# A change to a kernel

A Trainium2 kernel in Tile for eight cores. Each change is traced through the code before it is run; then its result is given, and at the end why.

## The inputs

From the reference program:

~~~python
kernel_name = 'mk_adj_preln_d2_adj_512_702b9b'
_drawn_inputs = setup_float32
def setup_float32(seed: int = 0):
    np.random.seed(seed)
    _w = jnp.asarray
    def _rec_inputs():
        import jax
        import jax.numpy as jnp
        _gk = jax.random.key(0)
        x = -0.0002928 + 1 * jax.random.normal(jax.random.fold_in(_gk, 1), (4096, 512), jnp.float32)
        _w = (1.0 + jnp.arange(4096, dtype=jnp.float32)) ** -0.5
        _w = _w / _w.mean()
        _pij = jnp.clip(0.00195312 * _w[:, None] * _w[None, :], 0.0, 1.0)
        _a = jax.random.uniform(jax.random.fold_in(_gk, 2), (4096, 4096)) < _pij
        _af = _a.astype(jnp.float32)
        adj = _af
        return x, adj
    x, adj = _rec_inputs()
    def _L0_gnn_setup():
        import jax, jax.numpy as jnp
        import numpy as np
        N = 8192
        D_IN = 512
        D_OUT = 512
        NEG_BIG = -9000000000000000.0
        key = jax.random.key(0)
        kx, ka, kw, kb, kn, ke = jax.random.split(key, 6)
        x = jax.random.normal(kx, (N, D_IN), dtype=jnp.float32)
        adj = (jax.random.uniform(ka, (N, N)) > 0.9).astype(jnp.float32)
        stdv = 1.0 / np.sqrt(D_OUT)
        weight = jax.random.uniform(kw, (D_IN, D_OUT), minval=-stdv, maxval=stdv, dtype=jnp.float32)
        bias = jax.random.uniform(kb, (D_OUT,), minval=-stdv, maxval=stdv, dtype=jnp.float32)
        node_w = jax.random.uniform(kn, (D_IN, 1), minval=-1.0, maxval=1.0, dtype=jnp.float32)
        stdv_e = 1.0 / np.sqrt(D_IN)
        edge_w = jax.random.uniform(ke, (D_IN, D_IN), minval=-stdv_e, maxval=stdv_e, dtype=jnp.float32)
        return {'x': x, 'adj': adj, 'weight': weight, 'bias': bias, 'node_w': node_w, 'edge_w': edge_w}
    _L0_gnn_all = _L0_gnn_setup()
    _L0_gnn_in = {k: v for k, v in _L0_gnn_all.items() if k in ('weight', 'bias', 'node_w', 'edge_w', )}
    del _L0_gnn_all
    def _L1_gnn_setup():
        import jax, jax.numpy as jnp
        import numpy as np
        key = jax.random.key(0)
        k1, k2, k3 = jax.random.split(key, 3)
        N, D_in, D_out = (8192, 512, 512)
        features = jax.random.normal(k1, (N, D_in), dtype=jnp.float32)
        adj = jax.random.uniform(k2, (N, N), dtype=jnp.float32)
        limit = float(np.sqrt(6.0 / (D_in + D_out)))
        weight = jax.random.uniform(k3, (D_in, D_out), dtype=jnp.float32, minval=-limit, maxval=limit)
        return {'features': features, 'adj': adj, 'weight': weight}
    _L1_gnn_all = _L1_gnn_setup()
    _L1_gnn_in = {k: v for k, v in _L1_gnn_all.items() if k in ('weight', )}
    del _L1_gnn_all
    return {
        "x": x,
        "adj": adj,
        "L0_gnn_weight": _L0_gnn_in["weight"],
        "L0_gnn_bias": _L0_gnn_in["bias"],
        "L0_gnn_node_w": _L0_gnn_in["node_w"],
        "L0_gnn_edge_w": _L0_gnn_in["edge_w"],
        "L1_gnn_weight": _L1_gnn_in["weight"],
    }
def setup_float32(seed=0):
    import zlib
    import numpy as np
    out = dict(_drawn_inputs(seed))
    spreads = {}
    factors = {'L0_gnn_weight': 29.767, 'L0_gnn_node_w': 28.863, 'L0_gnn_edge_w': 35.327}
    for name, (base, spread) in spreads.items():
        noise = np.random.default_rng([zlib.crc32(name.encode()), seed]).standard_normal(out[name].shape)
        drawn = base * np.exp(spread * noise) if base else spread * noise
        out[name] = jnp.asarray(drawn.astype(out[name].dtype))
    for name, factor in factors.items():
        out[name] = (out[name] * factor).astype(out[name].dtype)
    return out
def setup_inputs():
    return {k: jnp.asarray(v).astype(jnp.bfloat16) for k, v in setup_float32(0).items()}
~~~

## The kernel

This version passes the check below.

~~~python
from contextlib import ExitStack
from concourse import mybir
BF = mybir.dt.bfloat16
F32 = mybir.dt.float32
I32 = mybir.dt.int32
PE = mybir.EngineType.PE
ALU = mybir.AluOpType
ACT = mybir.ActivationFunctionType
AX = mybir.AxisListType
ALL = [list(range(8))]
def input_shard_spec():
    cores = ("core_a", "core_b", "hbm")
    return {"x": (cores, None), "adj": (cores, None)}
def kernel(tc, ins, outs):
    with ExitStack() as ctx:
        _kernel(ctx, tc, ins, outs[0])
def _kernel(ctx, tc, ins, out):
    nc = tc.nc
    x, adj = ins["x"], ins["adj"]
    w0, b0 = ins["L0_gnn_weight"], ins["L0_gnn_bias"]
    nw, ew, w1 = ins["L0_gnn_node_w"], ins["L0_gnn_edge_w"], ins["L1_gnn_weight"]
    big = ctx.enter_context(tc.sbuf_pool(name="big", bufs=1))
    wk = ctx.enter_context(tc.sbuf_pool(name="wk", bufs=1))
    ps = ctx.enter_context(tc.psum_pool(name="ps", bufs=1))
    ctx.enter_context(tc.manual_schedule(engines={PE, mybir.EngineType.Activation, mybir.EngineType.DVE, mybir.EngineType.SP}))
    g1 = [big.tile([128, 2, 8, 512], BF, name=f"g1_{b}") for b in range(2)]
    g2 = [big.tile([128, 8, 512], BF, name=f"g2_{t}") for t in range(4)]
    lg_all = big.tile([128, 8, 4], F32, name="lg_all")
    adjT = [big.tile([128, 16, 4, 32], F32, name=f"adjT{t}") for t in range(4)]
    adjn = [big.tile([128, 4, 1024], BF, name=f"adjn{t}") for t in range(4)]
    xt = [big.tile([128, 512], BF, name=f"xt{t}") for t in range(4)]
    x1s = [big.tile([128, 512], F32, name=f"x1_{t}") for t in range(4)]
    hhT = [big.tile([128, 4, 128], BF, name=f"hhT{t}") for t in range(4)]
    nwb = big.tile([128, 512], BF, name="nwb")
    bb = big.tile([128, 512], BF, name="bb")
    idf = big.tile([128, 128], F32, name="idf")
    sel = big.tile([128, 4, 32], F32, name="sel")
    grp = big.tile([128, 4], F32, name="grp")
    ones = big.tile([128, 128], F32, name="ones")
    eps = big.tile([128, 1], F32, name="eps")
    lg = big.tile([128, 4], F32, name="lg")
    att = big.tile([128, 4], F32, name="att")
    nd = big.tile([128, 64], F32, name="nd")
    rsum = [big.tile([128, 4], F32, name=f"rsum{t}") for t in range(4)]
    def piece(t):
        return g1[t // 2][:, t % 2]
    def wload(w, nm, *deps):
        t = wk.tile([128, 2, 2, 512], BF, name=nm, tag="w", bufs=2)
        after(nc.sync.dma_start(out=t[:], in_=w.rearrange("(kb p e) n -> p kb e n", p=128, e=2)), *deps)
        return t
    def after(later, *insts):
        for i in insts:
            tc.add_manual_dep(later.ins, i.ins.name, mybir.DependencyInfo(
                mybir.DependencyClass.Sync, mybir.DependencyReason.DATA), reason="order of use")
        return later
    adjr = adj.rearrange("(b g i e) j -> b e i g j", g=4, i=32, e=2)
    def adj_load(t, *insts):
        for q in range(4):
            after(nc.sync.dma_start(out=adjn[t][q * 32:(q + 1) * 32],
                                    in_=adjr[t // 2, t % 2][:, :, q * 1024:(q + 1) * 1024]), *insts)
    xr = x.rearrange("(b p e) f -> b e p f", p=128, e=2)
    for t in range(4):
        nc.sync.dma_start(out=xt[t][:], in_=xr[t // 2, t % 2])
        if t == 1:
            ewt = wload(ew, "ewt")
    adj_load(0)
    zero = wk.tile([128, 1024], F32, name="mk", tag="mk", bufs=6)
    nc.vector.memset(zero[:, 0:256], 0.0)
    nc.vector.memset(eps[:], 1e-5)
    nc.scalar.activation(nd[:, 0:1], eps[:], ACT.Sqrt)
    nc.gpsimd.memset(idf[:], 0.0)
    nc.gpsimd.affine_select(out=idf[:], in_=idf[:], compare_op=ALU.not_equal, fill=1.0, base=0,
                            pattern=[[-1, 128]], channel_multiplier=1)
    nc.gpsimd.memset(ones[:], 1.0)
    warm = ps.tile([128, 512], F32, name="warm", tag="acc", bufs=3)
    for i in range(9):
        nc.tensor.matmul(warm[:], zero[:].bitcast(BF)[:, 0:128], zero[:].bitcast(BF)[:, 0:512], start=True, stop=True)
    def stats(src):
        st = wk.tile([128, 6], F32, name="st", tag="st", bufs=4)
        mv = wk.tile([128, 2], F32, name="mv", tag="mv", bufs=6)
        rs = wk.tile([128, 2], F32, name="rs", tag="rs", bufs=6)
        nc.vector.bn_stats(st[:], src)
        nc.vector.bn_aggr(mv[:], st[:])
        nc.scalar.activation(rs[:, 1:2], mv[:, 1:2], ACT.Sqrt, bias=eps[:], scale=1.0)
        return mv, rs
    def normed(src, mv, rs):
        nc.vector.reciprocal(rs[:, 0:1], rs[:, 1:2])
        n = wk.tile([128, 512], BF, name="n", tag="n", bufs=2)
        nc.vector.tensor_scalar(n[:], src, mv[:, 0:1], rs[:, 0:1], ALU.subtract, ALU.mult)
        return n
    def transposed(n):
        pt = ps.tile([128, 2, 128], F32, name="pt", tag="tr", bufs=2)
        for kb in range(2):
            nc.tensor.transpose(pt[:, kb], n[:].bitcast(F32)[:, kb * 128:(kb + 1) * 128], idf[:])
        return pt
    def relu_of(pt):
        hT = wk.tile([128, 512], BF, name="hT", tag="hT", bufs=4)
        nc.vector.tensor_scalar(hT[:], pt[:].rearrange("p a b -> p (a b)").bitcast(BF), 0.0, None, ALU.max)
        return hT[:].rearrange("p (kb i e) -> p kb i e", e=2, kb=2)
    def rows_matmul(hT, w):
        pm = ps.tile([128, 512], F32, name="pm", tag="s", bufs=3)
        for k in range(4):
            nc.tensor.matmul(pm[:], hT[:, k // 2, :, k % 2], w[:, k // 2, k % 2], start=(k == 0), stop=(k == 3))
        o = wk.tile([128, 512], BF, name="o", tag="o", bufs=4)
        return o, nc.scalar.activation(o[:], pm[:], ACT.Copy)
    def send(c, dst, src, sem):
        inc = c.remote_dma_broadcast_einops(dst, src, remote_sem=sem, repeat="R p f -> S p R f")
        c.wait_inc(sem, inc, acquire=[dst])
    def send_chunks(c, dst, src, sem):
        inc = c.remote_dma_broadcast_einops(dst, src, remote_sem=sem, repeat="R (s u) f -> S (R u) s f",
                                            sizes={"u": 16})
        c.wait_inc(sem, inc, acquire=[dst])
    def adj_prep(t, g):
        nc.vector.transpose(adjT[t][:, :, g], adjn[t][:, g].bitcast(F32).rearrange("p (r m u) -> p m r u", r=2, u=16))
        nc.vector.tensor_scalar(adjn[t][:, g], adjn[t][:, g], 0.0, -9e15, ALU.is_le, ALU.mult)
    masked = {}
    cmax = {}
    nmx = {}
    def natural(ap, b):
        return ap.rearrange("p (r b j e) -> p b r j e", r=2, b=2, e=2)[:, b]
    def score(t, g, b):
        if t not in cmax:
            cmax[t] = wk.tile([128, 4, 2], F32, name="cmax", tag="cmax", bufs=2)
        if (t, g) not in masked:
            masked[t, g] = wk.tile([128, 1024], F32, name="mk", tag="mk", bufs=6)
        pm = ps.tile([128, 2, 2, 128], F32, name="pm", tag="s", bufs=3)
        for k in range(4):
            for q in range(4):
                nc.tensor.matmul(pm[q * 32:(q + 1) * 32], hhT[t][:, k, g * 32:(g + 1) * 32],
                                 g1[b][:, :, 2 * q:2 * q + 2, k * 128:(k + 1) * 128], start=(k == 0), stop=(k == 3))
        nc.vector.tensor_tensor_reduce(
            natural(masked[t, g][:], b), pm[:].rearrange("p e r j -> p r j e"), natural(adjn[t][:, g], b),
            1.0, -3.0e38, ALU.add, ALU.max, cmax[t][:, g, b:b + 1])
    mx = {}
    def row_max(t):
        mx[t] = wk.tile([128, 4], F32, name="mx", tag="mx", bufs=2)
        nc.vector.tensor_reduce(mx[t][:], cmax[t][:], AX.X, ALU.max, negate=True)
    mq = {}
    def row_max_quadrants(t):
        pq = ps.tile([128, 2, 128], F32, name="pq", tag="tr", bufs=2)
        nc.tensor.transpose(pq[0:4, 0], mx[t][:], idf[:])
        mq[t] = wk.tile([4, 32], F32, name="mq", tag="mq", bufs=2)
        nc.vector.tensor_reduce(mq[t][:], pq[0:4, 0].rearrange("g (q i) -> g i q", q=4), AX.X, ALU.min)
    def exps(t):
        mr = wk.tile([4, 4, 32], F32, name="mr", tag="mr", bufs=1)
        nc.scalar.activation(mr[:], mq[t][:].unsqueeze(1).to_broadcast([4, 4, 32]), ACT.Copy)
        pq = ps.tile([128, 2, 128], F32, name="pq", tag="tr", bufs=2)
        nc.tensor.transpose(pq[:, 0, 0:4], mr[:].rearrange("g q i -> g (q i)"), idf[0:4, 0:4])
        nmx[t] = wk.tile([128, 4], F32, name="nmx", tag="nmx", bufs=2)
        nc.scalar.activation(nmx[t][:], pq[:, 0, 0:4], ACT.Copy)
        for g in range(4):
            nc.scalar.activation(adjn[t][:, g], masked[t, g][:], ACT.Exp, bias=nmx[t][:, g:g + 1], scale=1.0,
                                 accum_out=rsum[t][:, g:g + 1])
    PT = {}
    accs = {}
    def att_transpose(t, g):
        if t not in PT:
            PT[t] = wk.tile([128, 16, 4, 32], F32, name="PT", tag="PT", bufs=2)
        nc.vector.transpose(PT[t][:, :, g], adjn[t][:, g].bitcast(F32).rearrange("p (r m u) -> p m r u", r=2, u=16))
    def half(T, b):
        return T[:].bitcast(BF)[:, b * 8:b * 8 + 8]
    def att_mult(t, b):
        nc.vector.tensor_tensor(half(PT[t], b), half(PT[t], b), half(adjT[t], b), ALU.mult)
    def lhs(T, m, e):
        return T[:].bitcast(BF).rearrange("p m g (i e) -> p m e g i", e=2)[:, m, e]
    def attend(t, b, ss=range(8)):
        if b == 0 and ss[0] == 0:
            accs[t] = ps.tile([128, 512], F32, name="acc", tag="acc", bufs=3)
        for s in ss:
            for e in range(2):
                nc.tensor.matmul(accs[t][:], lhs(PT[t], b * 8 + s, e), g2[2 * b + e][:, s],
                                 start=(b == 0 and s == 0 and e == 0), stop=(b == 1 and s == 7 and e == 1))
    lgf = lg_all[:].rearrange("p a b -> p (a b)")
    def node_max():
        nc.vector.tensor_reduce(nd[:, 4:5], lgf, AX.X, ALU.max)
        p1 = ps.tile([128, 512], F32, name="p1", tag="s", bufs=3)
        nc.tensor.transpose(p1[0:1, 0:128], nd[:, 4:5], idf[:])
        nc.vector.tensor_reduce(nd[0:1, 0:1], p1[0:1, 0:128], AX.X, ALU.max, negate=True)
    def node_exp():
        p2 = ps.tile([128, 512], F32, name="p2", tag="s", bufs=3)
        nc.tensor.matmul(p2[:, 0:1], ones[0:1, :], nd[0:1, 0:1], start=True, stop=True)
        nc.vector.tensor_copy(nd[:, 1:2], p2[:, 0:1])
        nc.scalar.activation(nd[:, 16:48], lgf, ACT.Exp, bias=nd[:, 1:2], scale=1.0, accum_out=nd[:, 2:3])
        nc.scalar.activation(nd[:, 8:12], lg[:], ACT.Exp, bias=nd[:, 1:2], scale=1.0)
    def node_sum():
        p3 = ps.tile([128, 512], F32, name="p3", tag="s", bufs=3)
        nc.tensor.matmul(p3[:, 0:1], ones[:], nd[:, 2:3], start=True, stop=True)
        nc.vector.reciprocal(nd[:, 3:4], p3[:, 0:1])
        nc.vector.tensor_scalar(att[:], nd[:, 8:12], nd[:, 3:4], None, ALU.mult)
    scl = {}
    def scales(t):
        p4 = ps.tile([128, 2, 128], F32, name="p4", tag="tr", bufs=2)
        nc.tensor.matmul(p4[:, 0, 0:4], sel[:].rearrange("p q i -> p (q i)"), rsum[t][:], start=True, stop=True)
        w = wk.tile([128, 8], F32, name="sc", tag="sc", bufs=4)
        nc.vector.tensor_tensor_reduce(w[:, 0:4], p4[:, 0, 0:4], grp[:], 1.0, 0.0, ALU.mult, ALU.add, w[:, 4:5])
        nc.vector.reciprocal(w[:, 5:6], w[:, 4:5])
        nc.vector.tensor_tensor(w[:, 6:7], w[:, 5:6], att[:, t:t + 1], ALU.mult)
        scl[t] = w[:, 6:7]
    h2n, h2T = {}, {}
    def close0(t):
        nc.vector.scalar_tensor_tensor(x1s[t][:], accs[t][:], scl[t], x1s[t][:], ALU.mult, ALU.add)
        mv, rs = stats(x1s[t][:])
        h2n[t] = normed(x1s[t][:], mv, rs)
    def close0_transpose(t):
        h2T[t] = relu_of(transposed(h2n[t]))
    def close0_send(t):
        o, _ = rows_matmul(h2T[t], w1t)
        send_chunks(c, piece(t), o[:], c.sems[t])
    def layer1(t, pcs, first, last, tag="acc"):
        if first:
            accs[t] = ps.tile([128, 512], F32, name="acc", tag=tag, bufs=3)
        todo = [(pc, s) for pc in pcs for s in range(8)]
        for i, (pc, s) in enumerate(todo):
            nc.tensor.matmul(accs[t][:], lhs(adjT[t], pc // 2 * 8 + s, pc % 2), piece(pc)[:, s],
                             start=(first and i == 0), stop=(last and i == len(todo) - 1))
    outr = out.rearrange("(c b p e) f -> b e p c f", p=128, e=2, c=8)
    def close1(t):
        o = wk.tile([128, 512], BF, name="o", tag="o", bufs=4)
        nc.vector.scalar_tensor_tensor(o[:], accs[t][:], 0.0, x1s[t][:], ALU.max, ALU.add)
        send(c, g2[t][:], o[:], c.sems[t])
        nc.sync.dma_start(out=outr[t // 2, t % 2], in_=g2[t][:])
    cc = tc.collective(replica_groups=ALL, shared_outs=[g[:] for g in g1 + g2] + [lg_all[:]], sems=9)
    c = cc.__enter__()
    s1 = c.sems
    hTs, ev, sev = [], [], []
    def head(t):
        pm = ps.tile([128, 4, 128], F32, name="pm", tag="s", bufs=3)
        for kc in range(4):
            for k in range(4):
                nc.tensor.matmul(pm[:, kc], ewt[:, k // 2, k % 2, kc * 128:(kc + 1) * 128],
                                 hTs[t][:, k // 2, :, k % 2], start=(k == 0), stop=(k == 3))
        ev.append(nc.scalar.activation(hhT[t][:], pm[:], ACT.Copy))
        send(c, piece(t), hhT[t][:].rearrange("p a b -> p (a b)"), s1[t])
    def support(t):
        o, e = rows_matmul(hTs[t], w0t)
        sev.append(e)
        send_chunks(c, g2[t][:], o[:], s1[4 + t])
    st = {0: stats(xt[0][:]), 1: stats(xt[1][:])}
    for t in range(4):
        n = normed(xt[t][:], *st[t])
        if t < 2:
            st[t + 2] = stats(xt[t + 2][:])
        hTs.append(relu_of(transposed(n)))
        head(t)
    w0t = wload(w0, "w0t", ev[0])
    adj_load(1, ev[3])
    for g in range(4):
        adj_prep(0, g)
    support(0)
    support(1)
    nc.sync.dma_start(out=nwb[:], in_=nw[:, :].rearrange("k o -> (o k)").unsqueeze(0).to_broadcast([128, 512]))
    nc.sync.dma_start(out=bb[:], in_=b0[:].unsqueeze(0).to_broadcast([128, 512]))
    for t in range(4):
        nb = wk.tile([128, 1], F32, name="nb", tag="nb", bufs=2)
        mv, rs = st[t]
        nc.vector.scalar_tensor_tensor(nb[:], mv[:, 0:1], -1.0, rs[:, 0:1], ALU.mult, ALU.mult)
        if t % 2 == 0:
            hf2 = wk.tile([128, 1024], F32, name="mk", tag="mk", bufs=6)
        hf = hf2[:, t % 2 * 512:t % 2 * 512 + 512]
        nc.scalar.activation(hf, xt[t][:], ACT.Relu, bias=nb[:], scale=rs[:, 0:1])
        nc.vector.tensor_tensor_reduce(hf, hf, nwb[:], 1.0, 0.0, ALU.mult, ALU.add, lg[:, t:t + 1])
        nc.gpsimd.tensor_tensor(x1s[t][:], xt[t][:], bb[:], ALU.add)
    send(c, lg_all[:], lg[:], s1[8])
    nc.vector.tensor_reduce(sel[:, 0], idf[:].rearrange("p (q i) -> p i q", q=4), AX.X, ALU.add)
    for q in range(1, 4):
        nc.vector.tensor_copy(sel[:, q], sel[:, 0])
    nc.vector.tensor_reduce(grp[:], idf[:].rearrange("p (q i) -> p q i", q=4), AX.X, ALU.add)
    for g in range(4):
        score(0, g, 0)
    support(2)
    adj_load(2, sev[0])
    support(3)
    adj_load(3, sev[3])
    w1t = wload(w1, "w1t", sev[3])
    cc.__exit__(None, None, None)
    for g in range(4):
        score(0, g, 1)
    row_max(0)
    for t in range(1, 4):
        for g in range(4):
            adj_prep(t, g)
            score(t, g, 0)
            if g == 0:
                row_max_quadrants(t - 1)
            score(t, g, 1)
            if g == 0:
                exps(t - 1)
            if t == 3:
                att_transpose(0, g)
                if g == 3:
                    att_mult(0, 0)
        row_max(t)
    att_mult(0, 1)
    attend(0, 0, range(0, 2))
    row_max_quadrants(3)
    attend(0, 0, range(2, 4))
    exps(3)
    cc = tc.collective(replica_groups=ALL, shared_outs=[g[:] for g in g1], sems=4)
    c = cc.__enter__()
    for g in range(4):
        att_transpose(1, g)
    attend(0, 0, range(4, 8))
    node_max()
    attend(0, 1, range(0, 3))
    node_exp()
    attend(0, 1, range(3, 6))
    node_sum()
    scales(0)
    att_mult(1, 0)
    att_mult(1, 1)
    attend(0, 1, range(6, 8))
    for t in range(1, 4):
        close0(t - 1)
        if t < 3:
            for g in range(4):
                att_transpose(t + 1, g)
            att_mult(t + 1, 0)
            att_mult(t + 1, 1)
        attend(t, 0)
        close0_transpose(t - 1)
        attend(t, 1, range(0, 2))
        close0_send(t - 1)
        attend(t, 1, range(2, 6))
        scales(t)
        attend(t, 1, range(6, 8))
    close0(3)
    layer1(0, (0, 1), True, False)
    close0_transpose(3)
    layer1(1, (0,), True, False)
    close0_send(3)
    cc.__exit__(None, None, None)
    layer1(1, (1,), False, False)
    layer1(2, (0, 1), True, False, "s")
    cc = tc.collective(replica_groups=ALL, shared_outs=[g[:] for g in g2], sems=4)
    c = cc.__enter__()
    layer1(0, (2, 3), False, True)
    close1(0)
    layer1(1, (2, 3), False, True)
    close1(1)
    layer1(2, (2, 3), False, True)
    close1(2)
    layer1(3, (0, 1, 2, 3), True, True)
    close1(3)
    cc.__exit__(None, None, None)
~~~

## The check

Each version is built for the chip and then run in the instruction-level simulator with its race detector on. The run must end, and the outputs must be finite and agree with the reference within bounds. A version can fail by a data race, a semaphore race, a deadlock, NaN or inf, wrong values, a read of memory that it has not written, or a refusal by the build. The simulator fills memory that was never written with NaN and refuses most reads of bytes that still belong to an earlier tile. Tile gives a tile its slot at its first write; tiles of one tag take their slots in the order in which the code first writes them, while other ready work may be reordered; a deadlock over slots is found when the kernel is built.

## Change 1, to the kernel above

~~~diff
--- before.py
+++ after.py
@@ -3,7 +3,6 @@
 BF = mybir.dt.bfloat16
 F32 = mybir.dt.float32
 I32 = mybir.dt.int32
-PE = mybir.EngineType.PE
 ALU = mybir.AluOpType
 ACT = mybir.ActivationFunctionType
 AX = mybir.AxisListType
@@ -22,7 +21,7 @@
     big = ctx.enter_context(tc.sbuf_pool(name="big", bufs=1))
     wk = ctx.enter_context(tc.sbuf_pool(name="wk", bufs=1))
     ps = ctx.enter_context(tc.psum_pool(name="ps", bufs=1))
-    ctx.enter_context(tc.manual_schedule(engines={PE, mybir.EngineType.Activation, mybir.EngineType.DVE, mybir.EngineType.SP}))
+    ctx.enter_context(tc.manual_schedule(engines=None))
     g1 = [big.tile([128, 2, 8, 512], BF, name=f"g1_{b}") for b in range(2)]
     g2 = [big.tile([128, 8, 512], BF, name=f"g2_{t}") for t in range(4)]
     lg_all = big.tile([128, 8, 4], F32, name="lg_all")
@@ -35,13 +34,13 @@
     bb = big.tile([128, 512], BF, name="bb")
     idf = big.tile([128, 128], F32, name="idf")
     sel = big.tile([128, 4, 32], F32, name="sel")
-    grp = big.tile([128, 4], F32, name="grp")
+    grp = big.tile([128, 4, 2], F32, name="grp")
     ones = big.tile([128, 128], F32, name="ones")
     eps = big.tile([128, 1], F32, name="eps")
     lg = big.tile([128, 4], F32, name="lg")
     att = big.tile([128, 4], F32, name="att")
     nd = big.tile([128, 64], F32, name="nd")
-    rsum = [big.tile([128, 4], F32, name=f"rsum{t}") for t in range(4)]
+    rsum = [big.tile([128, 4, 2], F32, name=f"rsum{t}") for t in range(4)]
     def piece(t):
         return g1[t // 2][:, t % 2]
     def wload(w, nm, *deps):
@@ -54,17 +53,19 @@
                 mybir.DependencyClass.Sync, mybir.DependencyReason.DATA), reason="order of use")
         return later
     adjr = adj.rearrange("(b g i e) j -> b e i g j", g=4, i=32, e=2)
-    def adj_load(t, *insts):
+    def adj_load(t, gs, *insts):
         for q in range(4):
-            after(nc.sync.dma_start(out=adjn[t][q * 32:(q + 1) * 32],
-                                    in_=adjr[t // 2, t % 2][:, :, q * 1024:(q + 1) * 1024]), *insts)
+            after(nc.sync.dma_start(out=adjn[t][q * 32:(q + 1) * 32, gs],
+                                    in_=adjr[t // 2, t % 2][:, gs, q * 1024:(q + 1) * 1024]), *insts)
     xr = x.rearrange("(b p e) f -> b e p f", p=128, e=2)
     for t in range(4):
         nc.sync.dma_start(out=xt[t][:], in_=xr[t // 2, t % 2])
         if t == 1:
             ewt = wload(ew, "ewt")
-    adj_load(0)
-    zero = wk.tile([128, 1024], F32, name="mk", tag="mk", bufs=6)
+    w0t = wload(w0, "w0t")
+    nc.sync.dma_start(out=nwb[:], in_=nw[:, :].rearrange("k o -> (o k)").unsqueeze(0).to_broadcast([128, 512]))
+    adj_load(0, slice(0, 2))
+    zero = wk.tile([128, 512], F32, name="mk", tag="mk", bufs=12)
     nc.vector.memset(zero[:, 0:256], 0.0)
     nc.vector.memset(eps[:], 1e-5)
     nc.scalar.activation(nd[:, 0:1], eps[:], ACT.Sqrt)
@@ -72,6 +73,11 @@
     nc.gpsimd.affine_select(out=idf[:], in_=idf[:], compare_op=ALU.not_equal, fill=1.0, base=0,
                             pattern=[[-1, 128]], channel_multiplier=1)
     nc.gpsimd.memset(ones[:], 1.0)
+    nc.vector.tensor_reduce(sel[:, 0], idf[:].rearrange("p (q i) -> p i q", q=4), AX.X, ALU.add)
+    for q in range(1, 4):
+        nc.vector.tensor_copy(sel[:, q], sel[:, 0])
+    for b in range(2):
+        nc.vector.tensor_reduce(grp[:, :, b], idf[:].rearrange("p (q i) -> p q i", q=4), AX.X, ALU.add)
     warm = ps.tile([128, 512], F32, name="warm", tag="acc", bufs=3)
     for i in range(9):
         nc.tensor.matmul(warm[:], zero[:].bitcast(BF)[:, 0:128], zero[:].bitcast(BF)[:, 0:512], start=True, stop=True)
@@ -112,45 +118,41 @@
         c.wait_inc(sem, inc, acquire=[dst])
     def adj_prep(t, g):
         nc.vector.transpose(adjT[t][:, :, g], adjn[t][:, g].bitcast(F32).rearrange("p (r m u) -> p m r u", r=2, u=16))
-        nc.vector.tensor_scalar(adjn[t][:, g], adjn[t][:, g], 0.0, -9e15, ALU.is_le, ALU.mult)
-    masked = {}
-    cmax = {}
-    nmx = {}
+        eng = nc.vector if t < 2 else nc.gpsimd
+        eng.tensor_scalar(adjn[t][:, g], adjn[t][:, g], 0.0, -9e15, ALU.is_le, ALU.mult)
+    masked, cmax, mx, nmx = {}, {}, {}, {}
     def natural(ap, b):
-        return ap.rearrange("p (r b j e) -> p b r j e", r=2, b=2, e=2)[:, b]
+        return ap.rearrange("p (r b f) -> p b r f", r=2, b=2)[:, b]
     def score(t, g, b):
         if t not in cmax:
             cmax[t] = wk.tile([128, 4, 2], F32, name="cmax", tag="cmax", bufs=2)
-        if (t, g) not in masked:
-            masked[t, g] = wk.tile([128, 1024], F32, name="mk", tag="mk", bufs=6)
+        mk = masked[t, g, b] = wk.tile([128, 512], F32, name="mk", tag="mk", bufs=12)
         pm = ps.tile([128, 2, 2, 128], F32, name="pm", tag="s", bufs=3)
         for k in range(4):
             for q in range(4):
                 nc.tensor.matmul(pm[q * 32:(q + 1) * 32], hhT[t][:, k, g * 32:(g + 1) * 32],
                                  g1[b][:, :, 2 * q:2 * q + 2, k * 128:(k + 1) * 128], start=(k == 0), stop=(k == 3))
         nc.vector.tensor_tensor_reduce(
-            natural(masked[t, g][:], b), pm[:].rearrange("p e r j -> p r j e"), natural(adjn[t][:, g], b),
+            mk[:].rearrange("p (r j e) -> p r j e", r=2, e=2), pm[:].rearrange("p e r j -> p r j e"),
+            natural(adjn[t][:, g], b).rearrange("p r (j e) -> p r j e", e=2),
             1.0, -3.0e38, ALU.add, ALU.max, cmax[t][:, g, b:b + 1])
-    mx = {}
     def row_max(t):
-        mx[t] = wk.tile([128, 4], F32, name="mx", tag="mx", bufs=2)
-        nc.vector.tensor_reduce(mx[t][:], cmax[t][:], AX.X, ALU.max, negate=True)
-    mq = {}
-    def row_max_quadrants(t):
-        pq = ps.tile([128, 2, 128], F32, name="pq", tag="tr", bufs=2)
-        nc.tensor.transpose(pq[0:4, 0], mx[t][:], idf[:])
-        mq[t] = wk.tile([4, 32], F32, name="mq", tag="mq", bufs=2)
-        nc.vector.tensor_reduce(mq[t][:], pq[0:4, 0].rearrange("g (q i) -> g i q", q=4), AX.X, ALU.min)
+        m = wk.tile([128, 4], F32, name="mx", tag="mx", bufs=2)
+        nc.vector.tensor_reduce(m[:], cmax[t][:], AX.X, ALU.max, negate=True)
+        mx[t] = wk.tile([32, 4, 4], F32, name="mq", tag="mq", bufs=2)
+        for q in range(4):
+            nc.scalar.activation(mx[t][:, q], m[q * 32:(q + 1) * 32], ACT.Copy)
     def exps(t):
-        mr = wk.tile([4, 4, 32], F32, name="mr", tag="mr", bufs=1)
-        nc.scalar.activation(mr[:], mq[t][:].unsqueeze(1).to_broadcast([4, 4, 32]), ACT.Copy)
-        pq = ps.tile([128, 2, 128], F32, name="pq", tag="tr", bufs=2)
-        nc.tensor.transpose(pq[:, 0, 0:4], mr[:].rearrange("g q i -> g (q i)"), idf[0:4, 0:4])
+        m = wk.tile([32, 4], F32, name="mr", tag="mr", bufs=2)
+        nc.vector.tensor_reduce(m[:], mx[t][:].rearrange("p q g -> p g q"), AX.X, ALU.min)
         nmx[t] = wk.tile([128, 4], F32, name="nmx", tag="nmx", bufs=2)
-        nc.scalar.activation(nmx[t][:], pq[:, 0, 0:4], ACT.Copy)
-        for g in range(4):
-            nc.scalar.activation(adjn[t][:, g], masked[t, g][:], ACT.Exp, bias=nmx[t][:, g:g + 1], scale=1.0,
-                                 accum_out=rsum[t][:, g:g + 1])
+        for q in range(4):
+            nc.scalar.activation(nmx[t][q * 32:(q + 1) * 32], m[:], ACT.Copy)
+        for b in range(2):
+            for g in range(4):
+                nc.scalar.activation(natural(adjn[t][:, g], b), masked[t, g, b][:].rearrange("p (r f) -> p r f", r=2),
+                                     ACT.Exp, bias=nmx[t][:, g:g + 1], scale=1.0,
+                                     accum_out=rsum[t][:, g, b:b + 1])
     PT = {}
     accs = {}
     def att_transpose(t, g):
@@ -173,34 +175,39 @@
     lgf = lg_all[:].rearrange("p a b -> p (a b)")
     def node_max():
         nc.vector.tensor_reduce(nd[:, 4:5], lgf, AX.X, ALU.max)
-        p1 = ps.tile([128, 512], F32, name="p1", tag="s", bufs=3)
+        p1 = ps.tile([128, 256], F32, name="p1", tag="tr", bufs=2)
         nc.tensor.transpose(p1[0:1, 0:128], nd[:, 4:5], idf[:])
         nc.vector.tensor_reduce(nd[0:1, 0:1], p1[0:1, 0:128], AX.X, ALU.max, negate=True)
     def node_exp():
-        p2 = ps.tile([128, 512], F32, name="p2", tag="s", bufs=3)
+        p2 = ps.tile([128, 256], F32, name="p2", tag="tr", bufs=2)
         nc.tensor.matmul(p2[:, 0:1], ones[0:1, :], nd[0:1, 0:1], start=True, stop=True)
         nc.vector.tensor_copy(nd[:, 1:2], p2[:, 0:1])
         nc.scalar.activation(nd[:, 16:48], lgf, ACT.Exp, bias=nd[:, 1:2], scale=1.0, accum_out=nd[:, 2:3])
         nc.scalar.activation(nd[:, 8:12], lg[:], ACT.Exp, bias=nd[:, 1:2], scale=1.0)
     def node_sum():
-        p3 = ps.tile([128, 512], F32, name="p3", tag="s", bufs=3)
+        p3 = ps.tile([128, 256], F32, name="p3", tag="tr", bufs=2)
         nc.tensor.matmul(p3[:, 0:1], ones[:], nd[:, 2:3], start=True, stop=True)
         nc.vector.reciprocal(nd[:, 3:4], p3[:, 0:1])
         nc.vector.tensor_scalar(att[:], nd[:, 8:12], nd[:, 3:4], None, ALU.mult)
     scl = {}
     def scales(t):
         p4 = ps.tile([128, 2, 128], F32, name="p4", tag="tr", bufs=2)
-        nc.tensor.matmul(p4[:, 0, 0:4], sel[:].rearrange("p q i -> p (q i)"), rsum[t][:], start=True, stop=True)
-        w = wk.tile([128, 8], F32, name="sc", tag="sc", bufs=4)
-        nc.vector.tensor_tensor_reduce(w[:, 0:4], p4[:, 0, 0:4], grp[:], 1.0, 0.0, ALU.mult, ALU.add, w[:, 4:5])
-        nc.vector.reciprocal(w[:, 5:6], w[:, 4:5])
-        nc.vector.tensor_tensor(w[:, 6:7], w[:, 5:6], att[:, t:t + 1], ALU.mult)
-        scl[t] = w[:, 6:7]
+        nc.tensor.matmul(p4[:, 0, 0:8], sel[:].rearrange("p q i -> p (q i)"), rsum[t][:].rearrange("p g b -> p (g b)"),
+                         start=True, stop=True)
+        w = wk.tile([128, 12], F32, name="sc", tag="sc", bufs=4)
+        nc.vector.tensor_tensor_reduce(w[:, 0:8], p4[:, 0, 0:8], grp[:].rearrange("p g b -> p (g b)"), 1.0, 0.0,
+                                       ALU.mult, ALU.add, w[:, 8:9])
+        nc.vector.reciprocal(w[:, 9:10], w[:, 8:9])
+        nc.vector.tensor_tensor(w[:, 10:11], w[:, 9:10], att[:, t:t + 1], ALU.mult)
+        scl[t] = w[:, 10:11]
     h2n, h2T = {}, {}
+    st = {}
     def close0(t):
         nc.vector.scalar_tensor_tensor(x1s[t][:], accs[t][:], scl[t], x1s[t][:], ALU.mult, ALU.add)
-        mv, rs = stats(x1s[t][:])
-        h2n[t] = normed(x1s[t][:], mv, rs)
+    def close0_norm(t):
+        st[t] = stats(x1s[t][:])
+    def close0_normed(t):
+        h2n[t] = normed(x1s[t][:], *st[t])
     def close0_transpose(t):
         h2T[t] = relu_of(transposed(h2n[t]))
     def close0_send(t):
@@ -235,95 +242,145 @@
         o, e = rows_matmul(hTs[t], w0t)
         sev.append(e)
         send_chunks(c, g2[t][:], o[:], s1[4 + t])
-    st = {0: stats(xt[0][:]), 1: stats(xt[1][:])}
+    pts, ns = [], []
+    st[0] = stats(xt[0][:])
+    st[1] = stats(xt[1][:])
+    ns.append(normed(xt[0][:], *st[0]))
+    pts.append(transposed(ns[0]))
+    st[2] = stats(xt[2][:])
+    ns.append(normed(xt[1][:], *st[1]))
+    pts.append(transposed(ns[1]))
+    hTs.append(relu_of(pts[0]))
+    head(0)
+    st[3] = stats(xt[3][:])
+    hTs.append(relu_of(pts[1]))
+    ns.append(normed(xt[2][:], *st[2]))
+    pts.append(transposed(ns[2]))
+    head(1)
+    ns.append(normed(xt[3][:], *st[3]))
+    hTs.append(relu_of(pts[2]))
+    pts.append(transposed(ns[3]))
+    head(2)
+    hTs.append(relu_of(pts[3]))
+    head(3)
+    adj_load(0, slice(2, 4), ev[1])
+    adj_load(1, slice(0, 4), ev[1])
+    nbs, hfs = [], []
     for t in range(4):
-        n = normed(xt[t][:], *st[t])
-        if t < 2:
-            st[t + 2] = stats(xt[t + 2][:])
-        hTs.append(relu_of(transposed(n)))
-        head(t)
-    w0t = wload(w0, "w0t", ev[0])
-    adj_load(1, ev[3])
-    for g in range(4):
-        adj_prep(0, g)
-    support(0)
-    support(1)
-    nc.sync.dma_start(out=nwb[:], in_=nw[:, :].rearrange("k o -> (o k)").unsqueeze(0).to_broadcast([128, 512]))
+        mv, rs = st[t]
+        nbs.append(wk.tile([128, 1], F32, name="nb", tag="nb", bufs=4))
+        nc.vector.scalar_tensor_tensor(nbs[t][:], mv[:, 0:1], -1.0, rs[:, 0:1], ALU.mult, ALU.mult)
+    adj_prep(0, 0)
+    adj_prep(0, 1)
+    for t in range(4):
+        support(t)
+        hfs.append(wk.tile([128, 512], F32, name="mk", tag="mk", bufs=12))
+        nc.scalar.activation(hfs[t][:], xt[t][:], ACT.Relu, bias=nbs[t][:], scale=st[t][1][:, 0:1])
+        nc.vector.tensor_tensor_reduce(hfs[t][:], hfs[t][:], nwb[:], 1.0, 0.0, ALU.mult, ALU.add, lg[:, t:t + 1])
+    send(c, lg_all[:], lg[:], s1[8])
     nc.sync.dma_start(out=bb[:], in_=b0[:].unsqueeze(0).to_broadcast([128, 512]))
-    for t in range(4):
-        nb = wk.tile([128, 1], F32, name="nb", tag="nb", bufs=2)
-        mv, rs = st[t]
-        nc.vector.scalar_tensor_tensor(nb[:], mv[:, 0:1], -1.0, rs[:, 0:1], ALU.mult, ALU.mult)
-        if t % 2 == 0:
-            hf2 = wk.tile([128, 1024], F32, name="mk", tag="mk", bufs=6)
-        hf = hf2[:, t % 2 * 512:t % 2 * 512 + 512]
-        nc.scalar.activation(hf, xt[t][:], ACT.Relu, bias=nb[:], scale=rs[:, 0:1])
-        nc.vector.tensor_tensor_reduce(hf, hf, nwb[:], 1.0, 0.0, ALU.mult, ALU.add, lg[:, t:t + 1])
-        nc.gpsimd.tensor_tensor(x1s[t][:], xt[t][:], bb[:], ALU.add)
-    send(c, lg_all[:], lg[:], s1[8])
-    nc.vector.tensor_reduce(sel[:, 0], idf[:].rearrange("p (q i) -> p i q", q=4), AX.X, ALU.add)
-    for q in range(1, 4):
-        nc.vector.tensor_copy(sel[:, q], sel[:, 0])
-    nc.vector.tensor_reduce(grp[:], idf[:].rearrange("p (q i) -> p q i", q=4), AX.X, ALU.add)
-    for g in range(4):
-        score(0, g, 0)
-    support(2)
-    adj_load(2, sev[0])
-    support(3)
-    adj_load(3, sev[3])
+    adj_load(2, slice(0, 4), sev[1])
+    adj_load(3, slice(0, 4), sev[3])
     w1t = wload(w1, "w1t", sev[3])
     cc.__exit__(None, None, None)
+    for t in range(4):
+        nc.gpsimd.tensor_tensor(x1s[t][:], xt[t][:], bb[:], ALU.add)
+    for t in range(2):
+        for g in range(4):
+            if t or g >= 2:
+                adj_prep(t, g)
+            score(t, g, 0)
     for g in range(4):
         score(0, g, 1)
     row_max(0)
-    for t in range(1, 4):
+    exps(0)
+    for g in range(4):
+        score(1, g, 1)
+    row_max(1)
+    def PTs(t):
         for g in range(4):
-            adj_prep(t, g)
-            score(t, g, 0)
-            if g == 0:
-                row_max_quadrants(t - 1)
-            score(t, g, 1)
-            if g == 0:
-                exps(t - 1)
-            if t == 3:
-                att_transpose(0, g)
-                if g == 3:
-                    att_mult(0, 0)
-        row_max(t)
+            att_transpose(t, g)
+    adj_prep(2, 0)
+    score(2, 0, 0)
+    exps(1)
+    score(2, 0, 1)
+    adj_prep(2, 1)
+    score(2, 1, 0)
+    score(2, 1, 1)
+    adj_prep(2, 2)
+    PTs(0)
+    att_mult(0, 0)
+    score(2, 2, 0)
+    adj_prep(2, 3)
+    score(2, 2, 1)
+    score(2, 3, 0)
+    attend(0, 0)
     att_mult(0, 1)
-    attend(0, 0, range(0, 2))
-    row_max_quadrants(3)
-    attend(0, 0, range(2, 4))
+    score(2, 3, 1)
+    row_max(2)
+    adj_prep(3, 0)
+    score(3, 0, 0)
+    exps(2)
+    node_max()
+    score(3, 0, 1)
+    attend(0, 1, range(0, 4))
+    node_exp()
+    adj_prep(3, 1)
+    score(3, 1, 0)
+    score(3, 1, 1)
+    PTs(1)
+    attend(0, 1, range(4, 8))
+    node_sum()
+    att_mult(1, 0)
+    adj_prep(3, 2)
+    score(3, 2, 0)
+    score(3, 2, 1)
+    att_mult(1, 1)
+    attend(1, 0, range(0, 4))
+    scales(0)
+    adj_prep(3, 3)
+    score(3, 3, 0)
+    score(3, 3, 1)
+    row_max(3)
+    close0(0)
+    attend(1, 0, range(4, 8))
     exps(3)
     cc = tc.collective(replica_groups=ALL, shared_outs=[g[:] for g in g1], sems=4)
     c = cc.__enter__()
-    for g in range(4):
-        att_transpose(1, g)
-    attend(0, 0, range(4, 8))
-    node_max()
-    attend(0, 1, range(0, 3))
-    node_exp()
-    attend(0, 1, range(3, 6))
-    node_sum()
-    scales(0)
-    att_mult(1, 0)
-    att_mult(1, 1)
-    attend(0, 1, range(6, 8))
-    for t in range(1, 4):
-        close0(t - 1)
-        if t < 3:
-            for g in range(4):
-                att_transpose(t + 1, g)
-            att_mult(t + 1, 0)
-            att_mult(t + 1, 1)
-        attend(t, 0)
-        close0_transpose(t - 1)
-        attend(t, 1, range(0, 2))
-        close0_send(t - 1)
-        attend(t, 1, range(2, 6))
-        scales(t)
-        attend(t, 1, range(6, 8))
+    PTs(2)
+    attend(1, 1)
+    att_mult(2, 0)
+    att_mult(2, 1)
+    scales(1)
+    close0(1)
+    close0_norm(0)
+    attend(2, 0)
+    close0_normed(0)
+    close0_norm(1)
+    close0_normed(1)
+    close0_transpose(0)
+    PTs(3)
+    att_mult(3, 0)
+    att_mult(3, 1)
+    attend(2, 1, range(0, 3))
+    close0_send(0)
+    close0_transpose(1)
+    attend(2, 1, range(3, 6))
+    close0_send(1)
+    scales(2)
+    attend(2, 1, range(6, 8))
+    close0(2)
+    close0_norm(2)
+    close0_normed(2)
+    attend(3, 0)
+    close0_transpose(2)
+    scales(3)
+    attend(3, 1, range(0, 3))
+    close0_send(2)
+    attend(3, 1, range(3, 8))
     close0(3)
+    close0_norm(3)
+    close0_normed(3)
     layer1(0, (0, 1), True, False)
     close0_transpose(3)
     layer1(1, (0,), True, False)
~~~

### Trace

1. Hunks in order.
 - The constant `PE` goes; `manual_schedule(engines=None)`.
 - `grp` and `rsum[t]` grow to [128,4,2].
 - `adj_load` gains a slice `gs`; `w0t` and `nwb` load early; `adjn[0]` loads in two parts.
 - Tag `mk` changes from 6 x 4 KiB to 12 x 2 KiB.
 - `sel` and `grp` are built early.
 - `adj_prep` masks on GpSimd for t >= 2.
 - `score` writes one half-width tile per (t, g, b).
 - `row_max` and `exps` use partition-shifted ScalarE copies (tags `mx`, `mq`, `mr`, `nmx`) in place of PE transposes.
 - `p1`, `p2`, `p3` move from PSUM tag `s` to `tr`.
 - `scales` works on 8 columns.
 - `close0` is split into three functions; `st` becomes a shared dict.
 - The main schedule is rewritten.

2. Names. `PE` occurred only in the old `manual_schedule` line. `stats` keeps its own local `st`, so the outer dict is not shadowed wrongly. `row_max_quadrants` has no caller left. All four `adj_load` calls pass a slice. Closed.

3. `engines=None`: the printed lines do not say whether this means every engine or none. The stricter reading, code order on every engine including GpSimd, is used below for deadlock. Data dependencies are tracked by Tile either way.

4. Space. The constant part: 131072 (g1, g2, adjT, adjn) + 16384 (xt, x1s, hhT) + 2048 (nwb, bb) + 1536 (idf, sel, ones) + 640 (small ones, padded to 32 bytes) = 151680. In `wk`: w 8192, mk 24576, PT 16384, n 2048, hT 4096, o 4096 = 59392. Small tags after: st 128, mv 192, rs 192, cmax 64, mx 64, mq 128, mr 64, nmx 64, nb 128, sc 256 = 1280. Total 212352. The Trainium skill's SBUF page gives about 208 KiB usable, 212992 bytes. The old small tags came to 1664 (mq 256, mr 512, nb 64, sc 128), so the total falls by 384. PSUM stays at 3+3+2 = 8 banks; `p1` at 256 fp32 matches `pt` at 1 KiB.

5. Head order. PE runs T0, T1, H0, T2, H1, T3, H2, H3. DVE runs stats0, stats1, normed0, stats2, normed1, relu0, stats3, relu1, normed2, normed3, relu2, relu3. ScalarE runs sqrt0, sqrt1, sqrt2, ev0, sqrt3, ev1 and so on. Is there a cycle? normed3 needs sqrt3, behind ev0, which needs H0, which needs relu0, earlier on DVE. T2 takes the slot of `pts[0]`, freed by relu0. Tag `n`: normed2 follows T0. No instruction points forward.

6. Loads on SP. `adj_load(0, slice(2, 4), ev[1])` blocks until ev1, which needs only ewt and xt, queued earlier. `w1t` takes the slot of `ewt`, whose last reader is H3; it also waits for sev[3]. `w0t` has the second slot from the start. `adj_prep(0,0)` and `(0,1)` read only groups 0 and 1, loaded first; groups 2 and 3 are prepared after the exit. Closed.

7. Layout of the half-width mask. `natural` gives [128,2,256] at offset r*512 + b*256; splitting f into (j e) gives the old addresses. `mk` as (r j e) matches `pm` as (r j e), shape [128,2,128,2]. `exps` reads (r f) and writes the same region of `adjn`, once both halves of that t are scored. `cmax[t][:, g, b]` is filled for all 8 pairs: t=2 ends at (2,3,1), t=3 at (3,3,1), each before its `row_max`.

8. Row maximum. `m` holds -max per (q i). Four ScalarE copies move partitions 32q..32q+31 to 0..31, into `mx[t][:, q]`, [32,4]. Every start is a multiple of 32, and each instruction has one input, so the two-input quadrant hazard of the skill's Vector page does not arise. The min over q in "p g q" gives [32,4]; copies put it back on all quadrants of `nmx[t]`. All 128 partitions are written before the Exp bias reads them.

9. Sums. `sel[p,(q i)]` is 1 where p%32 = i; the product puts the sum over quadrants in 8 columns (g b). `grp[p,g,b]` is 1 where p//32 = g, for both b, so `w[:,8:9]` adds the two halves of the right group. All 8 columns of `rsum` are written by `accum_out`. Closed on values.

10. Tag `mk` in first-write order: zero 0, hfs 1-4, (0,g,0) 5-8, (1,g,0) 9-12, (0,g,1) 13-16, (1,g,1) 17-20, (2,0,0) 21. Tile 12 needs one slot freed, zero's. Tiles 13-16 can take the hfs slots. Tiles 17-20 follow `exps(0)`, which frees eight slots. Is tile 21 stuck? `exps(1)` comes after `score(2, 0, 0)`, and its `tensor_reduce` sits behind that score on DVE. If tile 21 had to take the slot of (1,0,0), index 9 in strict rotation, DVE would wait for Exp, which waits for the DVE reduce: a cycle. But live tiles at that point are only the eight of t=1; `exps(0)` also freed 13-16, so four slots are free. Slots come from a free pool, not by rotation, so tile 21 gets one of them. At (3,0,0), before `exps(2)`, eight are live of twelve.

11. Other tags. `cmax` 2: cmax[2] first written after `row_max(0)`, cmax[3] after `row_max(1)`. `PT` 2: `PTs(2)` follows the last `attend(0, 1, ...)`, and `PTs(3)` follows `attend(1, 1)`. `acc` 3: acc2 takes warm's or acc0's slot; acc3 comes after `close0(0)` and `close0(1)`; layer1(0) and (1) come after `close0(3)`. `n` 2: normed 0 and 1 are both live, then both transposed before normed 2. `tr`: each tile's reader follows its writer at once, outside the head. `mv`/`rs` 6: the seventh reuses a head tile long read. No cycle.

12. Reading order. `att_mult(t, b)` precedes each `attend(t, b)`: (0,1) is multiplied before `attend(0, 1, range(0, 4))`, and (1,0), (1,1) before `attend(1, ...)`. `node_sum` precedes `scales(0)`; `exps(3)` precedes `scales(3)`; each `scales(t)` precedes `close0(t)`. The x1s adds precede `close0`.

13. GpSimd. The `tensor_scalar` mask touches only SBUF `adjn`, in place, after the DVE transpose reads it and before score reads it; Tile orders both pairs. GpSimd has no PSUM operand. Each core works on its own 16 partitions, so the skill's warning about stale reads across Q7 cores does not bite.

14. Collectives. The second opens after all score reads of g1. The third opens after all attend reads of g2. `lg_all` is read after the first exit. Nine, four and four semaphores are used as before.

15. Weighing. Nothing found fails on every schedule. The riskiest new access is the DVE write of `masked[2, 0, 0]` ahead of `exps(1)`; it is closed by `exps(0)`, which leaves four slots free. A smaller doubt is what `engines=None` does. The forecast is a pass.

Verdict before the run: it passes the check (chance of passing: 77 in 100).

### Result

The version passed the check.

## Why change 1 passed

A near version deadlocked:

~~~text
concourse.bass_interp.DeadlockException: Deadlock detected!
Tile mk_657 (needed by I-675, InstCustomDveAnt from kernel.py::135) is waiting for a slot of tag 'mk' (without tag= or offset=, a tile's tag is its name) of pool 'wk' (bufs=12); all of that tag's slots are held by mk_409, mk_428, mk_449, mk_470, mk_492, mk_513, mk_534, mk_555, mk_574, mk_593, mk_612, mk_631.
Tile pm_730 (needed by I-731, InstMatmult from kernel.py::133) is waiting for a slot of tag 's' of pool 'ps' (bufs=3); all of that tag's slots are held by pm_658, pm_692, pm_711.
If the tiles on a line above must be live at the same time, raise bufs= for their tag or give some of them another tag.
[cut]
~~~

From that version to this one:

~~~diff
--- before.py
+++ after.py
@@ -294,8 +294,7 @@
         score(0, g, 1)
     row_max(0)
+    exps(0)
     for g in range(4):
         score(1, g, 1)
-        if g == 0:
-            exps(0)
     row_max(1)
     def PTs(t):
~~~

The place that could most easily have broken is the supply of `mk` slots at `score(1, 0, 1)`. The tag has `bufs=12`, and every `score` call first-writes a new half-width tile. Before that call, `score(0, g, 0)`, `score(1, g, 0)` and `score(0, g, 1)` have each written four. Until `exps(0)` runs, those twelve are all still to be read by `exps(0)` or `exps(1)`, so no slot is free.

What keeps it right is `exps(0)`, standing directly after `row_max(0)` and before the loop of `score(1, g, 1)`. Its Exp reads free the eight tiles of t=0.

The near version differs only there: it calls `exps(0)` inside that loop, after `score(1, 0, 1)`. Its message fits: `mk_657`, needed by a DVE instruction (likely the `tensor_tensor_reduce` of `score(1, 0, 1)`), waits while exactly twelve tiles hold the tag. The `tensor_reduce` that opens `exps(0)` comes later in DVE's code order, so the frees wait on the instruction that needs them. `pm_730`, waiting for tag `s`, is likely the follow-on: the matmuls of that score and of the next two filled the three banks behind the stuck DVE.

The rule is from the check's statement (first write takes the slot) and the message. After `exps(0)`, the four `score(1, g, 1)` tiles and the first of t=2 fit in the eight freed slots.

On a chip. No chip run of this version is shown, and a pass in the simulator leaves that open.

The trace in hindsight. The forecast was right. Step 10 decided it: "Tiles 17-20 follow `exps(0)`, which frees eight slots" is the fact the near version lacks.

Step 2 is false: "All four `adj_load` calls pass a slice". There are five calls, two of them for t=0; all pass one.

Step 15 misplaces the risk: "The riskiest new access is the DVE write of `masked[2, 0, 0]`". Four slots are free there; at `masked[1, 0, 1]` none of twelve is free until `exps(0)` runs.

The sum in step 4, 212352 bytes, recounts, and the pass settles that it fits. Step 3 left `engines=None` open; the near version's deadlock fits its stricter reading on DVE, since a DVE free to reorder could have run the ready `tensor_reduce` of `exps(0)` first, and the pass shows that no deadlock follows from it here.

To carry over. When a tag's tiles are split into more, smaller ones and the schedule is rewritten, count the live tiles at each first write against `bufs`, and check that the reader that frees a slot does not wait, through its data or an engine's code order, on the write that needs it.
